# A change to a kernel

A Trainium2 kernel in Tile for eight cores. Each change is traced through the code before it is run; then its result is given, and at the end why.

## The inputs

From the reference program:

~~~python
kernel_name = 'mk_recurrent_d1_jaxref_r4_aa4fe6'
_drawn_inputs = setup_float32
def setup_float32(seed: int=0):
    np.random.seed(seed)
    _w = jnp.asarray
    def _L0_attn_setup():
        import jax, jax.numpy as jnp
        import numpy as np
        D_MODEL = 512
        N_HEADS = 16
        SEQ_LEN = 512
        BATCH = 2
        BIAS_MAX = 8.0
        def alibi_bias(n_heads, seq_len, dtype):
            pos = jnp.arange(1 - seq_len, 1, dtype=dtype)
            m = jnp.arange(1, n_heads + 1, dtype=dtype) * (BIAS_MAX / n_heads)
            slopes = 1.0 / 2.0 ** m
            return pos[None, :] * slopes[:, None]
        key = jax.random.key(0)
        k1, k2, k3 = jax.random.split(key, 3)
        s = 1.0 / np.sqrt(D_MODEL)
        x = jax.random.normal(k1, (BATCH, SEQ_LEN, D_MODEL), dtype=jnp.float32)
        Wqkv = jax.random.normal(k2, (3 * D_MODEL, D_MODEL), dtype=jnp.float32) * s
        b_qkv = jnp.zeros((3 * D_MODEL,), dtype=jnp.float32)
        Wout = jax.random.normal(k3, (D_MODEL, D_MODEL), dtype=jnp.float32) * s
        b_out = jnp.zeros((D_MODEL,), dtype=jnp.float32)
        return {'x': x, 'Wqkv': Wqkv, 'b_qkv': b_qkv, 'Wout': Wout, 'b_out': b_out}
    _L0_attn_in = _L0_attn_setup()
    def _L0_ffn_setup():
        import jax, jax.numpy as jnp
        import numpy as np
        DIM = 512
        HIDDEN = 2048
        NUM_EXPERTS = 2
        BATCH, SEQ = (4, 256)
        key = jax.random.key(0)
        k1, k2, k3, k4 = jax.random.split(key, 4)
        x = jax.random.normal(k1, (BATCH, SEQ, DIM), dtype=jnp.float32)
        w_router = jax.random.normal(k2, (NUM_EXPERTS, DIM), dtype=jnp.float32) * (1.0 / np.sqrt(DIM))
        w_fc = jax.random.normal(k3, (NUM_EXPERTS, HIDDEN, DIM), dtype=jnp.float32) * (1.0 / np.sqrt(DIM))
        w_proj = jax.random.normal(k4, (NUM_EXPERTS, DIM, HIDDEN), dtype=jnp.float32) * (1.0 / np.sqrt(HIDDEN))
        return {'x': x, 'w_router': w_router, 'w_fc': w_fc, 'w_proj': w_proj}
    _L0_ffn_in = _L0_ffn_setup()
    _d = {'L0_attn_x': _L0_attn_in['x'], 'L0_attn_Wqkv': _L0_attn_in['Wqkv'], 'L0_attn_b_qkv': _L0_attn_in['b_qkv'], 'L0_attn_Wout': _L0_attn_in['Wout'], 'L0_attn_b_out': _L0_attn_in['b_out'], 'L0_ffn_w_router': _L0_ffn_in['w_router'], 'L0_ffn_w_fc': _L0_ffn_in['w_fc'], 'L0_ffn_w_proj': _L0_ffn_in['w_proj']}
    _x0 = _d['L0_attn_x']
    _d['L0_attn_x'] = jax.random.normal(jax.random.fold_in(jax.random.key(0), 1), (8, 512, 512), dtype=_x0.dtype)
    del _x0
    return _d
def setup_float32(seed=0):
    import zlib
    import numpy as np
    out = dict(_drawn_inputs(seed))
    spreads = {'L0_attn_b_qkv': (0.0, 0.1), 'L0_attn_b_out': (0.0, 0.1)}
    factors = {}
    for name, (base, spread) in spreads.items():
        noise = np.random.default_rng([zlib.crc32(name.encode()), seed]).standard_normal(out[name].shape)
        drawn = base * np.exp(spread * noise) if base else spread * noise
        out[name] = jnp.asarray(drawn.astype(out[name].dtype))
    for name, factor in factors.items():
        out[name] = (out[name] * factor).astype(out[name].dtype)
    return out
def setup_inputs():
    return {k: jnp.asarray(v).astype(jnp.bfloat16) for k, v in setup_float32(0).items()}
~~~

## The kernel

This version passes the check below.

~~~python
import numpy as np
import concourse.bass as bass
from concourse import mybir
from concourse.kernels.custom_comms.operand import get_peer_info
from concourse.libnrt import PhysicalAddress
from concourse.replica_groups import logical_to_physical_core_id
BF = mybir.dt.bfloat16
F32 = mybir.dt.float32
F16 = mybir.dt.float16
I32 = mybir.dt.int32
ACT = mybir.ActivationFunctionType
ALU = mybir.AluOpType
AX = mybir.AxisListType
ET = mybir.EngineType
H = 16
NS = 576
def input_shard_spec():
    return {"L0_attn_x": (("core_a", "core_b", "hbm"), None, None)}
def _qwidth(h):
    return 128 if h < 2 else 256 if h < 5 else 512
def _exp_pieces():
    cols, table = {}, []
    for h in range(H):
        slope = 2.0 ** (-(h + 1) * 0.5)
        R = _qwidth(h)
        for kt in range(4):
            for a in range(0, 512, R):
                if a + R <= 128 * kt:
                    continue
                cols[h, kt, a] = len(table)
                k = 128 * kt + np.arange(128)
                table.append(slope * (k - (a + R / 2)))
    return cols, np.stack(table, 1).astype(np.float32)
EXP = {0: 0, 1: 0, 3: 1, 4: 1}
SLOT = {0: 0, 1: 128, 3: 320, 4: 448}
TBLK = {0: [0, 4], 1: [0, 1, 4, 3], 2: [0, 1, 4, 3], 3: [1, 3, 2]}
def kernel(tc, ins, outs):
    nc = tc.nc
    x, wqkv, bqkv = ins["L0_attn_x"], ins["L0_attn_Wqkv"], ins["L0_attn_b_qkv"]
    wout, bout = ins["L0_attn_Wout"], ins["L0_attn_b_out"]
    wr, wfc, wproj = ins["L0_ffn_w_router"], ins["L0_ffn_w_fc"], ins["L0_ffn_w_proj"]
    out = outs[0]
    V, S, G, PE = nc.vector, nc.scalar, nc.gpsimd, nc.tensor
    ecols, etab = _exp_pieces()
    NE = etab.shape[1]
    p = np.arange(128)
    tok = p[:, None] + 128 * np.arange(4)[None, :]
    blk = np.stack([p, 128 + p, 256 + p % 64, 320 + p, 448 + p], 1)
    thr = np.tile(64.0 * np.arange(9)[None, :], (128, 1))
    slopes = np.tile((2.0 ** (-0.5 * np.arange(1, 17)))[None, :], (128, 1))
    f32c = np.concatenate([etab, 575.0 - tok, blk, thr, slopes, np.tile(tok, (1, 4))], 1).astype(np.float32)
    f16c = np.concatenate([np.eye(128), (p[:, None] < p[None, :])], 1).astype(np.float16)
    f32d = nc.inline_tensor(f32c, name="f32c")
    f16d = nc.inline_tensor(f16c, name="f16c")
    from contextlib import ExitStack
    with ExitStack() as st:
        cst = st.enter_context(tc.sbuf_pool(name="cst", bufs=1))
        wrk = st.enter_context(tc.sbuf_pool(name="wrk", bufs=2))
        psum = st.enter_context(tc.psum_pool(name="psum", bufs=1))
        def ps(tag, bufs, dtype=F32, shape=(128, 512)):
            return psum.tile(list(shape), dtype, name=tag, tag=tag, bufs=bufs)
        x_sb = cst.tile([128, 4, 512], BF, name="x_sb")
        for t in range(4):
            (nc.sync if t % 2 == 0 else S).dma_start(out=x_sb[:, t, :], in_=x[0, t * 128 : (t + 1) * 128, :])
        fc = cst.tile([128, f32c.shape[1]], F32, name="fc")
        hc = cst.tile([128, f16c.shape[1]], F16, name="hc")
        bqk = cst.tile([8, 128], BF, name="bqk")
        wr2 = cst.tile([2, 512], BF, name="wr2")
        brow = cst.tile([1, 1024], BF, name="brow")
        idb = cst.tile([128, 128], BF, name="idb")
        pm = cst.tile([2, 128], BF, name="pm")
        ones16 = cst.tile([128, 128], F16, name="ones16")
        onesb = cst.tile([128, 128], BF, name="onesb")
        zrow = cst.tile([128, 512], BF, name="zrow")
        sched = tc.manual_schedule(engines={ET.PE, ET.Pool, ET.SP})
        sched.__enter__()
        G.dma_start(out=wr2[:], in_=wr[:, :])
        G.dma_start(out=bqk[:], in_=bqkv[0:1024].rearrange("(t p) -> t p", p=128))
        G.memset(pm[:], 1.0)
        G.affine_select(out=pm[:], in_=pm[:], pattern=[[0, 128]], compare_op=ALU.is_ge, fill=-1.0, base=0, channel_multiplier=-1)
        G.memset(idb[:], 1.0)
        G.affine_select(out=idb[:], in_=idb[:], pattern=[[1, 128]], compare_op=ALU.is_equal, fill=0.0, base=0, channel_multiplier=-1)
        G.dma_start(out=brow[:, 0:512], in_=bqkv[1024:1536].unsqueeze(0))
        G.dma_start(out=hc[:], in_=f16d[:, :])
        G.dma_start(out=fc[:], in_=f32d[:, :])
        G.dma_start(out=brow[:, 512:1024], in_=bout[:].unsqueeze(0))
        G.memset(onesb[:], 1.0)
        G.memset(ones16[:], 1.0)
        G.memset(zrow[:], 0.0)
        zrow4 = cst.tile([128, 512], BF, name="zrow4")
        G.memset(zrow4[:], 0.0)
        keep = cst.tile([128, 1], F32, name="keep")
        G.memset(keep[:], 1.0)
        ebias = fc[:, 0:NE]
        c575 = fc[:, NE : NE + 4]
        cblk = fc[:, NE + 4 : NE + 9]
        cthr = fc[:, NE + 9 : NE + 18]
        cslope = fc[:, NE + 18 : NE + 34]
        cqpos = fc[:, NE + 34 : NE + 50]
        id16 = hc[:, 0:128]
        tri16 = hc[:, 128:256]
        epst = cst.tile([128, 1], F32, name="epst")
        V.memset(epst[:], 1e-5)
        warm = cst.tile([128, 512], BF, name="warm")
        V.memset(warm[:], 0.0)
        wact = cst.tile([128, 1], F32, name="wact")
        S.activation(out=wact[:], in_=epst[:], func=ACT.Sqrt)
        woT = cst.tile([128, 4, 512], BF, name="woT")
        wfT = cst.tile([128, 2 * 4 * 2048], BF, name="wfT")
        wpT = cst.tile([128, 2 * 16 * 512], BF, name="wpT")
        xs = cst.tile([128, 4, NS], BF, name="xs")
        qT_all = cst.tile([128, 2048], BF, name="qT")
        kT_all = cst.tile([128, 2048], BF, name="kT")
        qT = [qT_all[:, g * 512 : g * 512 + 512] for g in range(4)]
        kT = [kT_all[:, g * 512 : g * 512 + 512] for g in range(4)]
        v_sb = cst.tile([128, 4, 512], BF, name="v_sb")
        s_sb = cst.tile([128, 4, 512], BF, name="s_sb")
        ctxT_all = cst.tile([128, 2048], BF, name="ctxT")
        ctxT = [ctxT_all[:, g * 512 : g * 512 + 512] for g in range(4)]
        pp_all = cst.tile([128, 5 * 512], BF, name="pp_all")
        ppT = [pp_all[:, b * 512 : b * 512 + 512] for b in range(5)]
        hw = cst.tile([128, 4], F32, name="hw")
        early = late = cst
        dpool = st.enter_context(tc.tile_pool(name="dram", bufs=1, space=bass.MemoryType.DRAM))
        xs_d = dpool.tile([NS, 512], BF, name="xs_d")
        y_d = dpool.tile([NS, 512], BF, name="y_d")
        r0 = cst.tile([128, 4096], BF, name="r0", tag="r0")
        r1 = cst.tile([128, 4096], BF, name="r1", tag="r1")
        wqT = [v.rearrange("p (k n) -> p k n", k=4) for v in (r0[:, 0:2048], r0[:, 2048:4096], r1[:, 0:2048])]
        xnTa = r1[:, 2048:4096].rearrange("p (k n) -> p k n", k=4)
        for i, a, b in ((0, 128, 256), (1, 128, 256), (2, 0, 512), (0, 256, 512), (1, 256, 512), (0, 0, 128), (1, 0, 128)):
            nc.sync.dma_start_transpose(out=wqT[i][:, :, a:b], in_=wqkv[i * 512 + a : i * 512 + b, :])
        wf4 = wfT[:].rearrange("p (e k n) -> p e k n", e=2, k=4)
        wp4 = wpT[:].rearrange("p (e j n) -> p e j n", e=2, j=16)
        wf8 = wfT[:].rearrange("p (e n) -> p e n", n=2048)
        def load_fc(e):
            for q in range(4):
                r = slice(q * 512, q * 512 + 512)
                nc.sync.dma_start_transpose(out=wf4[:, e, :, r], in_=wfc[e, r, :])
        def load_proj(e, qs=(0, 1, 2, 3)):
            for q in qs:
                r = slice(q * 512, q * 512 + 512)
                nc.sync.dma_start_transpose(out=wp4[:, e, q * 4 : q * 4 + 4, :], in_=wproj[e, :, r])
        load_fc(0)
        xn = early.tile([128, 4, 512], BF, name="xn")
        mv = early.tile([128, 4, 2], F32, name="mv")
        rstd = early.tile([128, 4], F32, name="rstd")
        for i in range(9):
            w = ps("av", 2)
            PE.matmul(w[:], lhsT=warm[:, 0:128], rhs=warm[:], start=True, stop=True)
        wdp = ps("s", 4)
        PE.matmul(wdp[:], lhsT=pm[:], rhs=wr2[:], start=True, stop=True)
        wd = wdp[:]
        bvb = cst.tile([128, 512], BF, name="bvb")
        bob = cst.tile([128, 512], BF, name="bob")
        bqkT = cst.tile([128, 8], F32, name="bqkT")
        def bn(t):
            st6 = wrk.tile([128, 6], F32, name="st6")
            V.bn_stats(out=st6[:], in_=x_sb[:, t, :])
            V.bn_aggr(out=mv[:, t, :], in_=st6[:])
            S.activation(out=rstd[:, t : t + 1], in_=mv[:, t, 1:2], func=ACT.Sqrt, bias=epst[:])
        m3 = early.tile([128, 2], F32, name="m3")
        ms3 = early.tile([128, 2], F32, name="ms3")
        def sum3():
            junk = wrk.tile([128, 512], BF, name="lr")
            S.activation(out=junk[:], in_=x_sb[:, 3, :], func=ACT.Copy, accum_out=m3[:, 0:1])
        def square3():
            S.activation(out=ms3[:, 0:1], in_=m3[:, 0:1], func=ACT.Copy, scale=-1.0 / 512)
            junk = wrk.tile([128, 512], BF, name="lr")
            S.activation(out=junk[:], in_=x_sb[:, 3, :], func=ACT.Square, bias=ms3[:, 0:1], accum_out=ms3[:, 1:2])
            S.activation(out=rstd[:, 3:4], in_=ms3[:, 1:2], func=ACT.Sqrt, scale=1.0 / 512, bias=epst[:])
        def center(t):
            return (mv[:, t, 0:1], ALU.subtract) if t < 3 else (ms3[:, 0:1], ALU.add)
        tps = {}
        def router(t):
            junk = wrk.tile([128, 512], F32, name="th")
            V.scalar_tensor_tensor(
                out=junk[:], in0=x_sb[:, t, :], scalar=center(t)[0], in1=wd[:], op0=center(t)[1], op1=ALU.mult,
                accum_out=dl[:, t : t + 1],
            )
        def norm(t):
            V.reciprocal(out=rstd[:, t : t + 1], in_=rstd[:, t : t + 1])
            V.tensor_scalar(
                out=xn[:, t, :], in0=x_sb[:, t, :], scalar1=center(t)[0], scalar2=rstd[:, t : t + 1],
                op0=center(t)[1], op1=ALU.mult,
            )
            tps[t] = tp = ps("hp", 2, BF) if t < 2 else ps("s", 4, BF)
            for k in range(4):
                PE.transpose(tp[:, k * 128 : (k + 1) * 128], xn[:, t, k * 128 : (k + 1) * 128], idb[:])
            for i in range((2, 1, 0, 0)[t]):
                w = ps("av", 2)
                PE.matmul(w[:], lhsT=warm[:, 0:128], rhs=warm[:], start=True, stop=True)
            if t == 1:
                bps = ps("av", 2, BF)
                PE.transpose(bps[:, 0:8], bqk[:], idb[0:8, 0:8])
                bb = ps("av", 2)
                PE.matmul(bb[:], lhsT=onesb[0:1, :], rhs=brow[:, 0:512], start=True, stop=True)
                biases.extend((bps, bb))
        biases = []
        def tcopy(t):
            src, dst = tps[t][:].rearrange("p (k q) -> p k q", k=4), xnTa[:, :, t * 128 : (t + 1) * 128]
            S.copy(out=dst, in_=src)
        dl = early.tile([128, 4], F32, name="dl")
        e0 = early.tile([128, 4], F16, name="e0")
        ne0 = early.tile([128, 4], F32, name="ne0")
        sc = early.tile([128, 5], F32, name="sc")
        sci = early.tile([128, 5], I32, name="sci")
        eoi = cst.tile([128, 10], I32, name="eoi")
        sc16 = early.tile([128, 4], F16, name="sc16")
        dn = early.tile([128, 2], F32, name="dn")
        dfirst = tc.manual_schedule(engines={ET.DVE})
        dfirst.__enter__()
        with tc.manual_schedule(engines={ET.Activation}):
            bn(0)
            sum3()
            bn(1)
            square3()
            norm(0)
            bn(2)
            tcopy(0)
            norm(1)
            tcopy(1)
            norm(2)
            tcopy(2)
            norm(3)
            tcopy(3)
            V.tensor_copy(out=bqkT[:], in_=biases[0][:, 0:8])
            for t in range(4):
                router(t)
            S.preload_act_table_set("natural_log_exp_and_others")
            S.copy(out=bvb[:], in_=biases[1][:])
            V.tensor_tensor(out=dl[:], in0=dl[:], in1=rstd[:], op=ALU.mult)
            V.tensor_scalar(out=e0[:], in0=dl[:], scalar1=0.0, scalar2=None, op0=ALU.is_ge)
            V.tensor_scalar(out=ne0[:], in0=dl[:], scalar1=0.0, scalar2=None, op0=ALU.is_lt)
            V.tensor_tensor(out=sc[:, 0:4], in0=ne0[:], in1=c575, op=ALU.mult)
        def val(t):
            a = ps("av", 2)
            for k in range(4):
                PE.matmul(a[:], lhsT=xnTa[:, k, t * 128 : (t + 1) * 128], rhs=wqT[2][:, k, :], start=k == 0, stop=k == 3)
            V.tensor_tensor(out=v_sb[:, t, :], in0=a[:], in1=bvb[:], op=ALU.add)
        def qk(g, parts=(0, 1)):
            for which in parts:
                dst = (qT, kT)[which]
                a = ps("hp", 2)
                o = g * 128
                for k in range(4):
                    PE.matmul(a[:], lhsT=wqT[which][:, k, o : o + 128], rhs=xnTa[:, k, :], start=k == 0, stop=k == 3)
                bc = bqkT[:, which * 4 + g : which * 4 + g + 1]
                if g == 1:
                    S.activation(out=dst[g], in_=a[:], func=ACT.Identity, bias=bc)
                else:
                    V.tensor_scalar(out=dst[g], in0=a[:], scalar1=bc, scalar2=None, op0=ALU.add)
        def reload():
            nc.sync.dma_start(out=wfT[:, 0:8192], in_=wfT[:, bass.ds(emid * 8192, 8192)])
            nc.sync.dma_start(out=wpT[:, 0:8192], in_=wpT[:, bass.ds(emid * 8192, 8192)])
        scale = 32.0 ** -0.5
        fsum = cst.tile([128, 10], F32, name="fsum")
        pts = {}
        later = []
        def do_later(n):
            for f, c in later[:n]:
                f(c)
            del later[:n]
        def scores(g, kt):
            q0 = 128 * kt
            pt = late.tile([128, 4, 512 - q0], BF, name=f"pt{kt}", bufs=2)
            sps = [ps("s", 4) for i in range(4)]
            for i in range(4):
                r = slice(32 * i, 32 * i + 32)
                PE.matmul(sps[i][:, q0:512], lhsT=kT[g][r, q0 : q0 + 128], rhs=qT[g][r, q0:512], start=True, stop=True)
            for i in range(4):
                h = 4 * g + i
                R = _qwidth(h)
                for a in range(0, 512, R):
                    lo, hi = max(a, q0), a + R
                    if hi <= lo:
                        continue
                    c = ecols[h, kt, a]
                    S.activation(
                        out=pt[:, i, lo - q0 : hi - q0], in_=sps[i][:, lo:hi], func=ACT.Exp, bias=ebias[:, c : c + 1], scale=scale
                    )
            G.affine_select(
                out=pt[:, :, 0:128], in_=pt[:, :, 0:128], pattern=[[0, 4], [1, 128]], compare_op=ALU.is_ge, fill=0.0,
                base=0, channel_multiplier=-1,
            )
            pts[g, kt] = pt
        def av(g):
            dp = ps("s", 4) if g == 3 else ps("av", 2)
            cp = ps("av", 2)
            for kt in range(4):
                for i in range(4):
                    r = slice(32 * i, 32 * i + 32)
                    PE.matmul(dp[r, 128 * kt : 512], lhsT=onesb[:, 0:32], rhs=pts[g, kt][:, i, :], start=kt == 0, stop=kt == 3, tile_position=(0, 32 * i))
            for kt in range(4):
                for i in range(4):
                    h = 4 * g + i
                    r = slice(32 * i, 32 * i + 32)
                    PE.matmul(cp[r, 128 * kt : 512], lhsT=v_sb[:, kt, h * 32 : h * 32 + 32], rhs=pts[g, kt][:, i, :], start=kt == 0, stop=kt == 3, tile_position=(0, 32 * i))
            dsb = wrk.tile([128, 512], F32, name="dsb")
            if g:
                S.activation(out=dsb[:], in_=dp[:], func=ACT.Ln)
                rd = wrk.tile([128, 512], F32, name="csb")
                S.activation(out=rd[:], in_=dsb[:], func=ACT.Exp, scale=-1.0, accum_out=fsum[:, g : g + 1])
                def check(c):
                    junk = wrk.tile([128, 512], BF, name="u")
                    V.tensor_scalar(
                        out=junk[:], in0=dsb[:], scalar1=43.0, scalar2=0.0, op0=ALU.is_lt, op1=ALU.add, accum_out=fsum[:, 4 + g : 5 + g]
                    )
                def divide(c):
                    V.tensor_tensor(out=ctxT[g], in0=cp[:], in1=rd[:], op=ALU.mult)
                later.extend([(check, 0), (divide, 0)])
                return
            csb = wrk.tile([128, 512], F32, name="csb")
            S.activation(out=dsb[:], in_=dp[:], func=ACT.Copy, accum_out=fsum[:, g : g + 1])
            S.copy(out=csb[:], in_=cp[:])
            def piece(c):
                r = slice(c * 128, c * 128 + 128)
                V.reciprocal(out=dsb[:, r], in_=dsb[:, r])
            def divide(c):
                G.tensor_tensor(out=ctxT[g], in0=csb[:], in1=dsb[:], op=ALU.mult)
            def total(c):
                junk = wrk.tile([128, 512], BF, name="u")
                S.activation(out=junk[:], in_=dsb[:], func=ACT.Copy, accum_out=fsum[:, 4 + g : 5 + g])
            later.extend((piece, c) for c in range(4))
            later.extend([(total, 0), (divide, 0)])
        def exact_attention():
            iok = wrk.tile([128, 512], F32, name="th")
            G.iota(iok[:], pattern=[[1, 512]], base=0, channel_multiplier=0, allow_small_or_imprecise_dtypes=True)
            with tc.For_i(0, 16, 1) as n:
                if True:
                    g = n // 4
                    kst = wrk.tile([128, 512], BF, name="lr", tag="lr")
                    V.tensor_copy(out=kst[:], in_=kT_all[:, bass.ds(g * 512, 512)])
                    vst = wrk.tile([128, 4, 128], BF, name="lm", tag="lm")
                    V.tensor_copy(out=vst[:], in_=v_sb[:, :, bass.ds(g * 128, 128)])
                    slp = wrk.tile([128, 4], F32, name="slp")
                    V.tensor_copy(out=slp[:], in_=cslope[:, bass.ds(g * 4, 4)])
                    qst = wrk.tile([128, 128], BF, name="qst")
                    V.tensor_copy(out=qst[:], in_=qT_all[:, bass.ds(n * 128, 128)])
                    qp = wrk.tile([128, 1], F32, name="qp")
                    V.tensor_copy(out=qp[:], in_=cqpos[:, bass.ds(n, 1)])
                    cp = ps("s", 4)
                    for i in range(4):
                        r = slice(32 * i, 32 * i + 32)
                        sp = ps("hp", 2)
                        PE.matmul(sp[:], lhsT=qst[r, :], rhs=kst[r, :], start=True, stop=True)
                        bt = wrk.tile([128, 512], F32, name="dsb")
                        V.tensor_scalar(out=bt[:], in0=iok[:], scalar1=qp[:], scalar2=-1e30, op0=ALU.is_gt, op1=ALU.mult)
                        V.scalar_tensor_tensor(out=bt[:], in0=iok[:], scalar=slp[:, i : i + 1], in1=bt[:], op0=ALU.mult, op1=ALU.add)
                        V.scalar_tensor_tensor(out=bt[:], in0=sp[:], scalar=scale, in1=bt[:], op0=ALU.mult, op1=ALU.add)
                        nm = wrk.tile([128, 1], F32, name="nm")
                        V.tensor_reduce(out=nm[:], in_=bt[:], axis=AX.X, op=ALU.max)
                        V.tensor_scalar(out=nm[:], in0=nm[:], scalar1=-1.0, scalar2=None, op0=ALU.mult)
                        den = wrk.tile([128, 1], F32, name="den")
                        S.activation(out=bt[:], in_=bt[:], func=ACT.Exp, bias=nm[:], accum_out=den[:])
                        V.reciprocal(out=den[:], in_=den[:])
                        pn = wrk.tile([128, 512], BF, name="u")
                        V.tensor_scalar(out=pn[:], in0=bt[:], scalar1=den[:], scalar2=None, op0=ALU.mult)
                        tp = ps("hp", 2, BF)
                        for kt in range(4):
                            PE.transpose(tp[:, kt * 128 : kt * 128 + 128], pn[:, kt * 128 : kt * 128 + 128], idb[:])
                        pT = wrk.tile([128, 512], BF, name="pT")
                        S.copy(out=pT[:], in_=tp[:])
                        for kt in range(4):
                            PE.matmul(
                                cp[r, 0:128], lhsT=vst[:, kt, r], rhs=pT[:, kt * 128 : kt * 128 + 128],
                                start=kt == 0, stop=kt == 3, tile_position=(0, 32 * i),
                            )
                    V.tensor_copy(out=ctxT_all[:, bass.ds(n * 128, 128)], in_=cp[:, 0:128])
        def outproj(t):
            a = ps("s", 4)
            for g in range(4):
                PE.matmul(a[:], lhsT=ctxT[g][:, t * 128 : (t + 1) * 128], rhs=woT[:, g, :], start=g == 0, stop=g == 3)
            V.tensor_tensor(out=s_sb[:, t, :], in0=a[:], in1=bob[:], op=ALU.add)
        def slots():
            rp = ps("av", 2)
            for t in range(4):
                for tt in range(t + 1):
                    PE.matmul(
                        rp[:, t : t + 1], lhsT=tri16 if tt == t else ones16[:], rhs=e0[:, tt : tt + 1], start=tt == 0, stop=tt == t
                    )
            for tt in range(4):
                PE.matmul(rp[:, 4:5], lhsT=ones16[:], rhs=e0[:, tt : tt + 1], start=tt == 0, stop=tt == 3)
            for tt in range(3):
                PE.matmul(rp[:, 5:6], lhsT=ones16[:], rhs=e0[:, tt : tt + 1], start=tt == 0, stop=tt == 2)
            V.tensor_tensor(out=sc[:, 0:4], in0=sc[:, 0:4], in1=rp[:, 0:4], op=ALU.add)
            V.tensor_tensor(out=sc[:, 4:5], in0=cblk[:, 0:1], in1=rp[:, 4:5], op=ALU.add)
            V.tensor_copy(out=sci[:], in_=sc[:])
            eo = early.tile([128, 9], F32, name="eo")
            V.tensor_scalar(out=eo[:], in0=cthr, scalar1=rp[:, 4:5], scalar2=4.0, op0=ALU.is_ge, op1=ALU.mult)
            V.tensor_copy(out=eoi[:, 0:9], in_=eo[:])
            V.tensor_scalar(out=eoi[:, 9:10], in0=cthr[:, 4:5], scalar1=rp[:, 4:5], scalar2=None, op0=ALU.is_ge)
            V.tensor_scalar(out=dn[:, 0:1], in0=rp[:, 4:5], scalar1=256.0, scalar2=None, op0=ALU.subtract)
            V.tensor_scalar(out=dn[:, 1:2], in0=rp[:, 5:6], scalar1=192.0, scalar2=None, op0=ALU.subtract)
            V.tensor_tensor(out=dn[:], in0=dn[:], in1=dn[:], op=ALU.mult)
            V.tensor_scalar(out=fsum[:, 8:10], in0=dn[:], scalar1=4096.5, scalar2=1e30, op0=ALU.is_gt, op1=ALU.mult)
            V.tensor_copy(out=sc16[:], in_=sc[:, 0:4])
            scat = []
            for t in range(5):
                scat.append(G.indirect_dma_start(
                    out=xs_d[:, :], out_offset=bass.IndirectOffsetOnAxis(ap=sci[0 : 128 if t < 4 else 64, t : t + 1], axis=0),
                    in_=xn[:, t, :] if t < 4 else zrow[0:64, :], in_offset=None,
                ))
            for i in range(5):
                for j in range(i):
                    tc.declare_no_dep(scat[i].ins, scat[j].ins, reason="every slot is written once")
        def weights():
            ab = early.tile([128, 4], F32, name="ab")
            V.tensor_scalar(out=ab[:], in0=dl[:], scalar1=-1.0, scalar2=None, op0=ALU.mult)
            V.tensor_tensor(out=ab[:], in0=ab[:], in1=dl[:], op=ALU.min)
            S.activation(out=ab[:], in_=ab[:], func=ACT.Exp)
            V.tensor_scalar(out=ab[:], in0=ab[:], scalar1=1.0, scalar2=None, op0=ALU.add)
            V.reciprocal(out=hw[:], in_=ab[:])
        qk(1)
        slots()
        weights()
        dfirst.__exit__(None, None, None)
        val(0)
        scores(1, 0)
        qk(2, (0,))
        val(1)
        val(2)
        scores(1, 1)
        qk(2, (1,))
        bb = ps("av", 2)
        PE.matmul(bb[:], lhsT=onesb[0:1, :], rhs=brow[:, 512:1024], start=True, stop=True)
        S.copy(out=bob[:], in_=bb[:])
        scores(1, 2)
        val(3)
        qk(3, (0,))
        scores(1, 3)
        qk(3, (1,))
        scores(2, 0)
        qk(0)
        scores(2, 1)
        nc.sync.dma_start_transpose(out=xs[:, :, :], in_=xs_d[:, :])
        load_proj(0)
        load_fc(1)
        load_proj(1)
        nc.sync.dma_start_transpose(out=woT[:, :, :], in_=wout[:, :])
        emid = nc.values_load(
            eoi[0:1, 9:10], engines=[ET.SP], min_val=0, max_val=1, skip_runtime_bounds_check_because="a comparison result",
        )
        scb = early.tile([128, 4, 128], F16, name="scb")
        G.tensor_copy(out=scb[:], in_=sc16[:].unsqueeze(2).to_broadcast([128, 4, 128]))
        def unpermuter():
            srp = ps("av", 2)
            for t in range(4):
                PE.matmul(srp[:, t * 128 : (t + 1) * 128], lhsT=scb[:, t, :], rhs=id16, start=True, stop=True)
            srow = early.tile([128, 512], F16, name="srow")
            V.tensor_copy(out=srow[:], in_=srp[:])
            for b in range(5):
                V.tensor_scalar(out=ppT[b], in0=srow[:], scalar1=cblk[:, b : b + 1], scalar2=None, op0=ALU.is_equal)
        big = cst
        recv = []
        for i in range(4):
            rt = cst.tile([128, 4096 if i < 2 else 3584], BF, name=f"r{i}", tag=f"r{i}")[:, 0:3584]
            a = 0
            for n in (512,) if i < 3 else (256, 256):
                recv.append(rt[:, 7 * a : 7 * (a + n)].rearrange("p (r d) -> p r d", r=7))
                a += n
        ysb, asb, yps = {}, {}, {}
        y_all = late.tile([128, 5 * 512], BF, name="y_all")
        for b in range(5):
            ysb[b] = y_all[:, b * 512 : b * 512 + 512]
        def fcg(b, jg):
            if jg == 0:
                asb[b] = late.tile([128, 16, 128], BF, name="a_sb", bufs=2)
            hp = ps("hp", 2)
            for jj in range(4):
                j = jg * 4 + jj
                for k in range(4):
                    PE.matmul(
                        hp[:, jj * 128 : (jj + 1) * 128], lhsT=wf4[:, EXP[b], k, j * 128 : (j + 1) * 128],
                        rhs=xs[:, k, SLOT[b] : SLOT[b] + 128], start=k == 0, stop=k == 3,
                    )
            hv = hp[:].rearrange("p (j q) -> p j q", j=4)
            lr = wrk.tile([128, 4, 128], BF, name="lr")
            lm = wrk.tile([128, 4, 128], BF, name="lm")
            if b == 3 or (b == 4 and jg > 1):
                S.activation(out=lr[:], in_=hv, func=ACT.Abs, scale=0.5)
            else:
                V.tensor_scalar(out=lr[:], in0=hv, scalar1=0.5, scalar2=None, op0=ALU.mult)
            V.tensor_tensor(out=lm[:], in0=hv, in1=lr[:], op=ALU.max)
            eng = G if b < 2 or (b == 4 and jg < 1) else V
            eng.tensor_tensor(out=asb[b][:, jg * 4 : jg * 4 + 4, :], in0=lm[:], in1=lm[:], op=ALU.mult)
            do_later(1)
        def proj(b, j0, j1):
            if j0 == 0:
                yps[b] = ps("av", 2)
            yp = yps[b]
            do_later(2)
            for j in range(j0, j1):
                PE.matmul(yp[:], lhsT=asb[b][:, j, :], rhs=wp4[:, EXP[b], j, :], start=j == 0, stop=j == 15)
            if j1 == 16:
                if b < 3:
                    V.tensor_copy(out=ysb[b][:], in_=yp[:])
                elif b == 3:
                    outcome(b)
        def outcome(b):
            V.scalar_tensor_tensor(
                out=ysb[b][:], in0=yps[b][:], scalar=keep[:], in1=zrow[:] if b == 3 else zrow4[:], op0=ALU.mult, op1=ALU.add
            )
        def mid_fc(m):
            hp = ps("hp", 2)
            for k in range(4):
                for q in range(2):
                    PE.matmul(
                        hp[64 * q : 64 * q + 64, :], lhsT=xs[:, k, 256:320], rhs=wf4[:, 0, k, (2 * m + q) * 512 : (2 * m + q + 1) * 512],
                        start=k == 0, stop=k == 3, tile_position=(0, 64 * q),
                    )
            lr = wrk.tile([128, 512], BF, name="lr")
            lm = wrk.tile([128, 512], BF, name="lm")
            S.activation(out=lr[:], in_=hp[:], func=ACT.Abs, scale=0.5)
            V.tensor_tensor(out=lm[:], in0=hp[:], in1=lr[:], op=ALU.max)
            if m:
                V.tensor_tensor(out=a2m[:, m, :], in0=lm[:], in1=lm[:], op=ALU.mult)
            else:
                S.activation(out=a2m[:, m, :], in_=lm[:], func=ACT.Square)
        def mid_turn(m):
            tp = ps("hp", 2, BF)
            for c in range(4):
                PE.transpose(tp[:, c * 128 : c * 128 + 128], a2m[:, m, c * 128 : c * 128 + 128], idb[:])
            if m:
                V.tensor_copy(out=atm[:, 512:1024], in_=tp[:])
            else:
                S.copy(out=atm[:, 0:512], in_=tp[:])
        a2m = xn[:, 0:2, :]
        atm = xn[:, 2:4, :].rearrange("p a b -> p (a b)")
        def mid_proj(c0, c1, half=None):
            if half != 1:
                yps[2, c0] = ps("av", 2)
            yp = yps[2, c0]
            for n in range(8) if half is None else range(half * 4, half * 4 + 4):
                m, c = divmod(n, 4)
                for q in range(2):
                    PE.matmul(
                        yp[64 * q : 64 * q + 64, 0 : c1 - c0], lhsT=atm[:, n * 128 + q * 64 : n * 128 + q * 64 + 64],
                        rhs=wp4[:, 0, (2 * m + q) * 4 + c, c0:c1], start=n == 0, stop=n == 7, tile_position=(0, 64 * q),
                    )
            if half == 0:
                return
            if c0:
                S.copy(out=ysb[2][:, c0:c1], in_=yp[:, 0 : c1 - c0])
            else:
                V.tensor_copy(out=ysb[2][:, c0:c1], in_=yp[:, 0 : c1 - c0])
        def exact_experts():
            with tc.For_i(0, 16, 1) as j:
                for proj_w in (False, True):
                    wn = wrk.tile([128, 4, 128], BF, name="lm")
                    if proj_w:
                        src = wproj[0, :, bass.ds(j * 128, 128)].rearrange("(c p) n -> p c n", p=128)
                    else:
                        src = wfc[0, bass.ds(j * 128, 128), :].rearrange("p (c n) -> p c n", c=4)
                    nc.sync.dma_start(out=wn[:], in_=src)
                    tp = ps("hp", 2, BF)
                    for c in range(4):
                        PE.transpose(tp[:, c * 128 : c * 128 + 128], wn[:, c, :], idb[:])
                    if proj_w:
                        S.copy(out=wpT[:, bass.ds(j * 512, 512)], in_=tp[:])
                    else:
                        S.copy(out=wf4[:, 0, :, bass.ds(j * 128, 128)], in_=tp[:].rearrange("p (c n) -> p c n", c=4))
            with tc.For_i(0, 9, 1) as i:
                eh = wrk.tile([128, 1], I32, name="eh")
                V.tensor_copy(out=eh[:], in_=eoi[:, bass.ds(i, 1)])
                eo = nc.values_load(
                    eh[0:1, 0:1], engines=[ET.DVE], min_val=0, max_val=4, skip_runtime_bounds_check_because="a comparison result times 4",
                )
                xh = wrk.tile([128, 4, 64], BF, name="u")
                V.tensor_copy(out=xh[:], in_=xs[:, :, bass.ds(i * 64, 64)])
                yac = wrk.tile([64, 512], F32, name="csb")
                V.memset(yac[:], 0.0)
                with tc.For_i(0, 16, 1) as j:
                    wk = wrk.tile([128, 4, 128], BF, name="lr")
                    V.tensor_copy(out=wk[:], in_=wf8[:, bass.ds(eo, 4), bass.ds(j * 128, 128)])
                    wj = wrk.tile([128, 512], BF, name="pT")
                    V.tensor_copy(out=wj[:], in_=wpT[:, bass.ds(eo * 2048 + j * 512, 512)])
                    hp = ps("hp", 2)
                    for k in range(4):
                        PE.matmul(hp[:, 0:64], lhsT=wk[:, k, :], rhs=xh[:, k, :], start=k == 0, stop=k == 3)
                    lm = wrk.tile([128, 2, 64], F32, name="lm")
                    V.tensor_scalar(out=lm[:, 0, :], in0=hp[:, 0:64], scalar1=0.5, scalar2=None, op0=ALU.mult)
                    V.tensor_tensor(out=lm[:, 1, :], in0=hp[:, 0:64], in1=lm[:, 0, :], op=ALU.max)
                    a = wrk.tile([128, 64], BF, name="qst")
                    V.tensor_tensor(out=a[:], in0=lm[:, 1, :], in1=lm[:, 1, :], op=ALU.mult)
                    yf = ps("s", 4)
                    PE.matmul(yf[0:64, :], lhsT=a[:], rhs=wj[:], start=True, stop=True)
                    V.tensor_tensor(out=yac[:], in0=yf[0:64, :], in1=yac[:], op=ALU.add)
                yh = wrk.tile([64, 512], BF, name="th")
                V.tensor_copy(out=yh[:], in_=yac[:])
                nc.sync.dma_start(out=y_d[bass.ds(i * 64, 64), :], in_=yh[:])
            V.memset(pp_all[:], 0.0)
            V.memset(keep[:], 0.0)
            for t, b, dst in ((0, 0, ysb[0]), (1, 4, zrow4[:]), (2, 3, zrow[:]), (3, 1, ysb[1])):
                G.indirect_dma_start(
                    out=dst, out_offset=None, in_=y_d[:, :], in_offset=bass.IndirectOffsetOnAxis(ap=sci[:, t : t + 1], axis=0),
                )
                V.tensor_copy(out=ppT[b][:, t * 128 : t * 128 + 128], in_=idb[:])
        ot = {}
        def gate(gp, t, c0, c1, o):
            u = wrk.tile([128, 512], BF, name="u")[:, 0 : c1 - c0]
            S.activation(out=u, in_=gp[:, c0:c1], func=ACT.Silu, scale=hw[:, t : t + 1])
            V.tensor_tensor(out=u, in0=u, in1=s_sb[:, t, c0:c1], op=ALU.mult)
            V.tensor_tensor(out=o, in0=u, in1=x_sb[:, t, c0:c1], op=ALU.add)
        def unperm(gp, t, blocks, first, last, c0=0, c1=512):
            for n, b in enumerate(blocks):
                PE.matmul(
                    gp[:, c0:c1], lhsT=ppT[b][:, t * 128 : (t + 1) * 128], rhs=ysb[b][:, c0:c1],
                    start=first and n == 0, stop=last and n == len(blocks) - 1,
                )
        def combine(t, gp=None):
            if gp is None:
                gp = ps("s", 4)
                unperm(gp, t, TBLK[t], True, True)
            else:
                unperm(gp, t, TBLK[t][-1:], False, True)
            ot[t] = late.tile([128, 512], BF, name=f"o{t}")
            gate(gp, t, 0, 512, ot[t][:])
        dsched = tc.manual_schedule(engines={ET.DVE})
        dsched.__enter__()
        fcg(0, 0)
        av(1)
        fcg(0, 1)
        scores(2, 2)
        fcg(0, 2)
        scores(2, 3)
        fcg(0, 3)
        scores(0, 0)
        fcg(1, 0)
        av(2)
        fcg(1, 1)
        scores(0, 1)
        proj(0, 0, 8)
        fcg(1, 2)
        scores(0, 2)
        proj(0, 8, 16)
        scores(0, 3)
        fcg(1, 3)
        scores(3, 0)
        fcg(4, 0)
        av(0)
        scores(3, 1)
        unpermuter()
        proj(1, 0, 8)
        fcg(4, 1)
        scores(3, 2)
        proj(1, 8, 16)
        scores(3, 3)
        reload()
        fcg(4, 2)
        av(3)
        pid = nc.sync.partition_id()
        with tc.collective(replica_groups=[list(range(8))], shared_outs=recv, sems=5) as cc:
            def send(i):
                for arm in tc.SwitchCoreId([ET.Pool], n=128):
                    rank = arm.logical % 8
                    base = arm.logical - rank
                    if rank == 0:
                        total = 0
                        for r in range(1, 8):
                            src = PhysicalAddress.from_phys(logical_to_physical_core_id(base + r, arm.node_id_4), node_id=arm.node_id_4)
                            total += bin(get_peer_info(src, arm.pa).peer_dma_mask).count("1")
                        cc.wait_entry_barrier(synchronizes=[recv[i]])
                        cc.wait_inc(cc.sems[i], total, acquire=[recv[i]])
                    else:
                        dst = PhysicalAddress.from_phys(logical_to_physical_core_id(base, arm.node_id_4), node_id=arm.node_id_4)
                        pi = get_peer_info(arm.pa, dst)
                        cc.remote_dma(
                            recv[i][:, rank - 1], ot[i][:], remote_sem=cc.sems[i], pid=pi.peer_pid,
                            routing_id=pi.peer_routing_id, dma_engine_mask=pi.peer_dma_mask,
                        )
            part = [(0, 0, 512), (1, 0, 512), (2, 0, 512), (3, 0, 256), (3, 256, 512)]
            def store(*turns):
                with tc.If(pid == 0):
                    for n, pieces in enumerate(turns):
                        for i in pieces:
                            t, c0, c1 = part[i]
                            r = slice(t * 128, t * 128 + 128)
                            if n % 2 == 0:
                                nc.sync.dma_start(out=out[0, r, c0:c1], in_=ot[i][:])
                            else:
                                nc.sync.dma_start(out=out[1:8, r, c0:c1].rearrange("r p d -> p r d"), in_=recv[i])
            do_later(len(later))
            V.tensor_scalar(out=fsum[:, 5:8], in0=fsum[:, 5:8], scalar1=511.5, scalar2=1e30, op0=ALU.is_lt, op1=ALU.mult)
            V.tensor_scalar(out=fsum[:, 1:4], in0=fsum[:, 1:4], scalar1=1e7, scalar2=None, op0=ALU.mult)
            fok = cst.tile([128, 10], F32, name="fok")
            fcnt = cst.tile([128, 1], F32, name="fcnt")
            V.tensor_scalar(out=fok[:], in0=fsum[:], scalar1=1e25, scalar2=0.0, op0=ALU.is_lt, op1=ALU.add, accum_out=fcnt[:])
            fcg(4, 3)
            fc16 = cst.tile([128, 1], F16, name="fc16")
            V.tensor_copy(out=fc16[:], in_=fcnt[:])
            fcg(3, 0)
            proj(4, 0, 8)
            fp = ps("s", 4)
            PE.matmul(fp[:, 0:1], lhsT=ones16[:], rhs=fc16[:], start=True, stop=True)
            flag = cst.tile([128, 1], I32, name="flag")
            V.tensor_copy(out=flag[:], in_=fp[:, 0:1])
            fcg(3, 1)
            proj(4, 8, 16)
            good = nc.values_load(
                flag[0:1, 0:1], min_val=0, max_val=1280, skip_runtime_bounds_check_because="a count of at most 1280",
            )
            with tc.If(good < 1280):
                exact_experts()
                exact_attention()
            outcome(4)
            fcg(3, 2)
            outproj(0)
            fcg(3, 3)
            combine(0)
            outproj(1)
            send(0)
            proj(3, 0, 16)
            store([0], [0])
            gp, t = {}, 3
            gp[1] = ps("s", 4)
            unperm(gp[1], 1, TBLK[1][:-1], True, False)
            mid_fc(0)
            combine(1, gp[1])
            send(1)
            outproj(2)
            combine(2)
            send(2)
            store([1], [1])
            mid_fc(1)
            mid_turn(0)
            outproj(3)
            for c in (0, 256):
                gp[c] = ps("s", 4)
                unperm(gp[c], t, TBLK[t][:-1], True, False, c, c + 256)
                ot[3 + c // 256] = late.tile([128, 256], BF, name=f"o{3 + c // 256}")
            mid_turn(1)
            def last(i, c):
                unperm(gp[c], t, TBLK[t][-1:], False, True, c, c + 256)
                gate(gp[c], t, c, c + 256, ot[i][:])
                send(i)
            mid_proj(0, 256)
            mid_proj(256, 512, 0)
            last(3, 0)
            mid_proj(256, 512, 1)
            last(4, 256)
            store([2], [2], [3], [3], [4], [4])
        dsched.__exit__(None, None, None)
        sched.__exit__(None, None, None)
~~~

## The check

Each version is built for the chip and then run in the instruction-level simulator with its race detector on. The run must end, and the outputs must be finite and agree with the reference within bounds. A version can fail by a data race, a semaphore race, a deadlock, NaN or inf, wrong values, a read of memory that it has not written, or a refusal by the build. The simulator fills memory that was never written with NaN and refuses most reads of bytes that still belong to an earlier tile. Tile gives a tile its slot at its first write; tiles of one tag take their slots in the order in which the code first writes them, while other ready work may be reordered; a deadlock over slots is found when the kernel is built. The race detector takes semaphore waits and drains, with what follows from them, as order. Queue order serves between TensorE's matmuls and transposes, except in the row-tile case below; on another engine it does not order a compute instruction's write after an earlier compute instruction's read, whatever the distance. It also counts as data races, when nothing orders them, two engines on one PSUM bank and 32-partition quadrant, reads included; two matmuls from different row tiles of one tiling mode into one bank and quadrant; and two Pool instructions in which different Q7 cores both read or both write the same 16 partitions, the cores being counted from each operand's start partition. A wait on an engine's compute instruction covers its earlier compute instructions. Most reads of SBUF or PSUM bytes last written under another tensor's name are refused, padding included.

## Change 1, to the kernel above

~~~diff
--- before.py
+++ after.py
@@ -33,7 +33,8 @@
     return cols, np.stack(table, 1).astype(np.float32)
 EXP = {0: 0, 1: 0, 3: 1, 4: 1}
 SLOT = {0: 0, 1: 128, 3: 320, 4: 448}
-TBLK = {0: [0, 4], 1: [0, 1, 4, 3], 2: [0, 1, 4, 3], 3: [1, 3, 2]}
+TBLK = {0: [0, 4], 1: [0, 4, 5], 2: [5, 1, 3], 3: [1, 3, 2]}
+HALVES = {1: (1, 3), 2: (4, 0)}
 def kernel(tc, ins, outs):
     nc = tc.nc
     x, wqkv, bqkv = ins["L0_attn_x"], ins["L0_attn_Wqkv"], ins["L0_attn_b_qkv"]
@@ -117,7 +118,10 @@
         s_sb = cst.tile([128, 4, 512], BF, name="s_sb")
         ctxT_all = cst.tile([128, 2048], BF, name="ctxT")
         ctxT = [ctxT_all[:, g * 512 : g * 512 + 512] for g in range(4)]
-        pp_all = cst.tile([128, 5 * 512], BF, name="pp_all")
+        pp_all = cst.tile([128, 5 * 512 + 256], BF, name="pp_all")
+        pph = {t: pp_all[:, 2432 + t * 128 : 2560 + t * 128] for t in (1, 2)}
+        yh_all = cst.tile([128, 1024], BF, name="yh_all")
+        yhs = {t: yh_all[:, t * 512 - 512 : t * 512] for t in (1, 2)}
         ppT = [pp_all[:, b * 512 : b * 512 + 512] for b in range(5)]
         hw = cst.tile([128, 4], F32, name="hw")
         early = late = cst
@@ -187,7 +191,7 @@
             tps[t] = tp = ps("hp", 2, BF) if t < 2 else ps("s", 4, BF)
             for k in range(4):
                 PE.transpose(tp[:, k * 128 : (k + 1) * 128], xn[:, t, k * 128 : (k + 1) * 128], idb[:])
-            for i in range((2, 1, 0, 0)[t]):
+            for i in range((2, 0, 0, 0)[t]):
                 w = ps("av", 2)
                 PE.matmul(w[:], lhsT=warm[:, 0:128], rhs=warm[:], start=True, stop=True)
             if t == 1:
@@ -207,7 +211,7 @@
         sci = early.tile([128, 5], I32, name="sci")
         eoi = cst.tile([128, 10], I32, name="eoi")
         sc16 = early.tile([128, 4], F16, name="sc16")
-        dn = early.tile([128, 2], F32, name="dn")
+        dn = early.tile([128, 3], F32, name="dn")
         dfirst = tc.manual_schedule(engines={ET.DVE})
         dfirst.__enter__()
         with tc.manual_schedule(engines={ET.Activation}):
@@ -254,7 +258,7 @@
             nc.sync.dma_start(out=wfT[:, 0:8192], in_=wfT[:, bass.ds(emid * 8192, 8192)])
             nc.sync.dma_start(out=wpT[:, 0:8192], in_=wpT[:, bass.ds(emid * 8192, 8192)])
         scale = 32.0 ** -0.5
-        fsum = cst.tile([128, 10], F32, name="fsum")
+        fsum = cst.tile([128, 11], F32, name="fsum")
         pts = {}
         later = []
         def do_later(n):
@@ -285,7 +289,7 @@
             )
             pts[g, kt] = pt
         def av(g):
-            dp = ps("s", 4) if g == 3 else ps("av", 2)
+            dp = ps("s", 4) if g in (0, 2, 3) else ps("av", 2)
             cp = ps("av", 2)
             for kt in range(4):
                 for i in range(4):
@@ -383,6 +387,8 @@
                 PE.matmul(rp[:, 4:5], lhsT=ones16[:], rhs=e0[:, tt : tt + 1], start=tt == 0, stop=tt == 3)
             for tt in range(3):
                 PE.matmul(rp[:, 5:6], lhsT=ones16[:], rhs=e0[:, tt : tt + 1], start=tt == 0, stop=tt == 2)
+            for tt in range(2):
+                PE.matmul(rp[:, 6:7], lhsT=ones16[:], rhs=e0[:, tt : tt + 1], start=tt == 0, stop=tt == 1)
             V.tensor_tensor(out=sc[:, 0:4], in0=sc[:, 0:4], in1=rp[:, 0:4], op=ALU.add)
             V.tensor_tensor(out=sc[:, 4:5], in0=cblk[:, 0:1], in1=rp[:, 4:5], op=ALU.add)
             V.tensor_copy(out=sci[:], in_=sc[:])
@@ -392,8 +398,9 @@
             V.tensor_scalar(out=eoi[:, 9:10], in0=cthr[:, 4:5], scalar1=rp[:, 4:5], scalar2=None, op0=ALU.is_ge)
             V.tensor_scalar(out=dn[:, 0:1], in0=rp[:, 4:5], scalar1=256.0, scalar2=None, op0=ALU.subtract)
             V.tensor_scalar(out=dn[:, 1:2], in0=rp[:, 5:6], scalar1=192.0, scalar2=None, op0=ALU.subtract)
+            V.tensor_scalar(out=dn[:, 2:3], in0=rp[:, 6:7], scalar1=128.0, scalar2=None, op0=ALU.subtract)
             V.tensor_tensor(out=dn[:], in0=dn[:], in1=dn[:], op=ALU.mult)
-            V.tensor_scalar(out=fsum[:, 8:10], in0=dn[:], scalar1=4096.5, scalar2=1e30, op0=ALU.is_gt, op1=ALU.mult)
+            V.tensor_scalar(out=fsum[:, 8:11], in0=dn[:], scalar1=4096.5, scalar2=1e30, op0=ALU.is_gt, op1=ALU.mult)
             V.tensor_copy(out=sc16[:], in_=sc[:, 0:4])
             scat = []
             for t in range(5):
@@ -424,7 +431,7 @@
         qk(2, (1,))
         bb = ps("av", 2)
         PE.matmul(bb[:], lhsT=onesb[0:1, :], rhs=brow[:, 512:1024], start=True, stop=True)
-        S.copy(out=bob[:], in_=bb[:])
+        V.tensor_copy(out=bob[:], in_=bb[:])
         scores(1, 2)
         val(3)
         qk(3, (0,))
@@ -497,6 +504,7 @@
                     V.tensor_copy(out=ysb[b][:], in_=yp[:])
                 elif b == 3:
                     outcome(b)
+                    V.tensor_copy(out=yhs[1][64:128, :], in_=ysb[3][64:128, :])
         def outcome(b):
             V.scalar_tensor_tensor(
                 out=ysb[b][:], in0=yps[b][:], scalar=keep[:], in1=zrow[:] if b == 3 else zrow4[:], op0=ALU.mult, op1=ALU.add
@@ -604,8 +612,9 @@
             V.tensor_tensor(out=o, in0=u, in1=x_sb[:, t, c0:c1], op=ALU.add)
         def unperm(gp, t, blocks, first, last, c0=0, c1=512):
             for n, b in enumerate(blocks):
+                pp, y = (pph[t], yhs[t]) if b == 5 else (ppT[b][:, t * 128 : (t + 1) * 128], ysb[b])
                 PE.matmul(
-                    gp[:, c0:c1], lhsT=ppT[b][:, t * 128 : (t + 1) * 128], rhs=ysb[b][:, c0:c1],
+                    gp[:, c0:c1], lhsT=pp, rhs=y[:, c0:c1],
                     start=first and n == 0, stop=last and n == len(blocks) - 1,
                 )
         def combine(t, gp=None):
@@ -649,6 +658,12 @@
         reload()
         fcg(4, 2)
         av(3)
+        for t in (1, 2):
+            for q in range(2):
+                r, b = slice(64 * q, 64 * q + 64), HALVES[t][q]
+                G.tensor_copy(out=pph[t][r, :], in_=ppT[b][r, t * 128 : t * 128 + 128])
+                if b < 2:
+                    G.tensor_copy(out=yhs[t][r, :], in_=ysb[b][r, :])
         pid = nc.sync.partition_id()
         with tc.collective(replica_groups=[list(range(8))], shared_outs=recv, sems=5) as cc:
             def send(i):
@@ -683,7 +698,7 @@
             do_later(len(later))
             V.tensor_scalar(out=fsum[:, 5:8], in0=fsum[:, 5:8], scalar1=511.5, scalar2=1e30, op0=ALU.is_lt, op1=ALU.mult)
             V.tensor_scalar(out=fsum[:, 1:4], in0=fsum[:, 1:4], scalar1=1e7, scalar2=None, op0=ALU.mult)
-            fok = cst.tile([128, 10], F32, name="fok")
+            fok = cst.tile([128, 11], F32, name="fok")
             fcnt = cst.tile([128, 1], F32, name="fcnt")
             V.tensor_scalar(out=fok[:], in0=fsum[:], scalar1=1e25, scalar2=0.0, op0=ALU.is_lt, op1=ALU.add, accum_out=fcnt[:])
             fcg(4, 3)
@@ -698,12 +713,13 @@
             fcg(3, 1)
             proj(4, 8, 16)
             good = nc.values_load(
-                flag[0:1, 0:1], min_val=0, max_val=1280, skip_runtime_bounds_check_because="a count of at most 1280",
+                flag[0:1, 0:1], min_val=0, max_val=1408, skip_runtime_bounds_check_because="a count of at most 1408",
             )
-            with tc.If(good < 1280):
+            with tc.If(good < 1408):
                 exact_experts()
                 exact_attention()
             outcome(4)
+            G.tensor_copy(out=yhs[2][0:64, :], in_=ysb[4][0:64, :])
             fcg(3, 2)
             outproj(0)
             fcg(3, 3)
~~~

### Trace

1. The diff, hunk by hunk.
- `TBLK`/`HALVES`: new block lists for token tiles 1 and 2; index 5 is a block of two halves.
- `pp_all` grows from 2560 to 2816 bf16 columns; `pph` gives two 128-column slices of it; `yh_all` is a new [128, 1024] bf16 tile in `cst`, with `yhs` slices.
- `norm`: one warm matmul on PSUM tag "av" is removed.
- `dn` goes from 2 to 3 columns; `fsum` and `fok` from 10 to 11.
- `av(g)`: `dp` for g = 0 and 2 moves from tag "av" to tag "s".
- `slots`: two matmuls into `rp[:, 6:7]`, plus the third `dn` column.
- `bob` copy moves from S to V.
- `proj`: a V copy of `ysb[3][64:128]` into `yhs[1]`.
- `unperm`: selects `pph`/`yhs` for b = 5.
- Six Pool copies after `av(3)`.
- The count limit becomes 1408.
- One Pool copy after `outcome(4)`.

2. Indices. For t = 1, `2432 + t * 128` gives 2560:2688; for t = 2, 2688:2816. The last equals the new width. `yhs` takes 0:512 and 512:1024. All are inside their tiles.

3. Do the new block lists cover every token? Expert 0 fills slots upward; expert 1 fills downward from 575. Let c2 and c3 be the expert 0 counts over 256 and 384 tokens. The tests bound c2 to 64..192 and c3 to 128..256. Tile 1, expert 0: slots at most 191, so block 0 and rows 0:64 of block 1. Expert 1: at most 192 ranks, so slots 384..575, block 4 and rows 64:128 of block 3. `HALVES[1] = (1, 3)` matches. Tile 2, expert 0: slots 64..255, so rows 64:128 of block 0 and all of block 1. Expert 1: slots 320..511, so block 3 and rows 0:64 of block 4. `HALVES[2] = (4, 0)` matches.

4. The count. `fok` has 11 columns by 128 partitions, 1408, matching `good < 1408`. On the exact path, `V.memset(pp_all[:], 0.0)` also zeroes `pph`; the identities sit on blocks 0, 4, 3 and 1 for tiles 0 to 3, and each is still in its list. The halves then contribute zero times a finite value.

5. `rp[:, 6:7]`: does its start flag break another group? The PSUM page says `first_mm` clears the bits of the bank but not the data. The earlier groups in `rp` are complete by then, so their sums stay. Closed.

6. PSUM slots. `dp` for g = 2 falls between `scores(0, 0)` and `scores(0, 1)` on tag "s". Its slot needs the Exp reads of `scores(0, 0)`, which depend only on earlier PE work. `cp` of av(2) is released by `divide`, run by `do_later(2)` before the first matmul of `proj(0, 0, 8)`. av(0) is followed by `srp` and `yps[1]`; their earlier holders are read by `divide(2)`, the `ysb[0]` copy and `S.copy(out=csb...)`. No cycle appears. Removing one warm tile only shifts the rotation, and `rp` takes the slot that the `bqkT` copy releases.

7. Who writes the new tiles before they are read? `combine(1, gp[1])` reads all 128 rows of `yhs[1]`: rows 0:64 from the Pool copy of `ysb[1]`, rows 64:128 from the V copy in `proj(3, 0, 16)`, which stands earlier. `combine(2)` reads `yhs[2]`: rows 64:128 from `ysb[0]`, rows 0:64 from the copy after `outcome(4)`. `pph` rows come from `ppT`, written by `unpermuter()`. Every row is written first.

8. Pool copies that start at partition 64. `G.tensor_copy(out=pph[1][64:128])` uses cores 0 to 3 on partitions 64..127, counting from the start partition. The `divide(0)` tensor_tensor, run by `fcg(4, 2)`, is an earlier Pool instruction on 128 partitions, where cores 4 to 7 read and write those partitions. The copy's data come from DVE, and no printed dependency joins it to that Pool instruction. The Trainium skill's GPSIMD page says consecutive Pool instructions are no barrier between cores. The bytes differ, but the check's wording counts shared partitions. This is a possible race unless the builder adds a wait.

9. Space. The growth is 512 + 2048 bytes per partition. Adding up what stands before the change, in bytes:
- x_sb 4096, fc (82 + 50 columns) 528, hc 512, bqk 256, wr2 1024, brow 2048, four 256-byte tiles 1024, zrow and zrow4 2048, warm 1024: 12560.
- woT 4096, wfT 32768, wpT 32768, xs 4608: running 86800.
- qT, kT, v_sb, s_sb, ctxT 20480: 107280. pp_all 5120: 112400.
- r0, r1 8192 each and r2, r3 7168 each: 143120.
- xn 4096, bvb and bob 2048, scb and srow 2048: 151312.
- y_all 5120, a_sb 2 x 4096, pt 2 x 10240, o0..o4 4096: 189200.
- wrk, two slots each: lr 1024, th 2048, dsb 2048, csb 2048, u 1024, lm 1024, qst 256, pT 1024, in all 10496 x 2 = 20992: 210192.
- Small tiles: about 500 bytes unpadded, about 1300 if each is padded to 32 bytes: 210.7 to 211.5 thousand.

10. The limit. The SBUF page gives 224 KiB active less 16 KiB of DMA scratch, about 208 KiB or 212992 bytes. The earlier version fits with roughly 1500 to 2300 bytes left. Adding 2560 gives about 213250 to 214050, over by about 260 to 1060 bytes. Does any removed tile give space back? The diff removes no SBUF tile: the dropped warm matmul and the moved `dp` are PSUM. Does a tag already share the new bytes? `yh_all` has its own name in `cst`, hence its own slot, and `pp_all` simply widens. The suspicion stands, with the margin depending on the approximate limit.

11. Remaining operands. The `bob` copy reads fp32 PSUM on V and writes SBUF, which is legal. The Pool copies touch SBUF only. The V copy keeps partition 64 on both sides.

12. Weighing. The routing, counts, slots and first writes hold. Two faults remain. The space overflow is met at build, before any run, and rests on a sum over all printed tiles. The Pool core overlap of step 8 would be met only in simulation. The forecast is that the build refuses for lack of SBUF space; the uncertainty lies in the exact usable limit.

Verdict before the run: the build refuses it (chance of passing: 23 in 100).

### Result

The version was refused by the build.

~~~text
ValueError: Not enough space for pool "wrk" with 20.875 kb per partition, max_allocated=0 in MemoryType.SB. There was 19.6875 kb per partition left
Pool allocated at kernel.py:80
~~~

## Trying a fix

Steps 9 and 10 found it: "wrk" needs 20.875 kb and 19.6875 kb is left, 1216 bytes short, after `yh_all` and the wider `pp_all` added 2560. Lending `yh_all` the 2048 bytes of dead `brow` supplies that. Step 8's Pool copies from partition 64 move to DVE.

~~~diff
--- before.py
+++ after.py
@@ -68,5 +68,5 @@
         bqk = cst.tile([8, 128], BF, name="bqk")
         wr2 = cst.tile([2, 512], BF, name="wr2")
-        brow = cst.tile([1, 1024], BF, name="brow")
+        brow = cst.tile([1, 1024], BF, name="brow", tag="brow")
         idb = cst.tile([128, 128], BF, name="idb")
         pm = cst.tile([2, 128], BF, name="pm")
@@ -121,6 +121,4 @@
         pp_all = cst.tile([128, 5 * 512 + 256], BF, name="pp_all")
         pph = {t: pp_all[:, 2432 + t * 128 : 2560 + t * 128] for t in (1, 2)}
-        yh_all = cst.tile([128, 1024], BF, name="yh_all")
-        yhs = {t: yh_all[:, t * 512 - 512 : t * 512] for t in (1, 2)}
         ppT = [pp_all[:, b * 512 : b * 512 + 512] for b in range(5)]
         hw = cst.tile([128, 4], F32, name="hw")
@@ -659,10 +657,13 @@
         fcg(4, 2)
         av(3)
+        yh_all = cst.tile([128, 1024], BF, name="yh_all", tag="brow")
+        yhs = {t: yh_all[:, t * 512 - 512 : t * 512] for t in (1, 2)}
         for t in (1, 2):
             for q in range(2):
                 r, b = slice(64 * q, 64 * q + 64), HALVES[t][q]
-                G.tensor_copy(out=pph[t][r, :], in_=ppT[b][r, t * 128 : t * 128 + 128])
+                eng = V if q else G
+                eng.tensor_copy(out=pph[t][r, :], in_=ppT[b][r, t * 128 : t * 128 + 128])
                 if b < 2:
-                    G.tensor_copy(out=yhs[t][r, :], in_=ysb[b][r, :])
+                    eng.tensor_copy(out=yhs[t][r, :], in_=ysb[b][r, :])
         pid = nc.sync.partition_id()
         with tc.collective(replica_groups=[list(range(8))], shared_outs=recv, sems=5) as cc:
~~~

Sharing the `brow` slot returns 2048 bytes against 1216 missing, so 832 stay free. The last reader of `brow` is the `bob` matmul, long before `yh_all` is first written, so no slot cycle should arise. The remaining Pool copies start at partition 0, where each core keeps its own partitions. The chief risk is a PSUM slot deadlock or a race that the space refusal hid; the slot orders recounted for "av" and "s" show none. Chance of passing: 80 in 100.

The patched version passed the check.

The run confirms that the space now suffices and that `yh_all` can follow `brow` in one slot; the patched version was not run on a chip. The patch cures the fault and keeps the block lists. It gives up Pool for three copies from partition 64, a move that no run tested alone. `scb` and `srow`, 1024 bytes each and last read in `unpermuter`, could have lent their bytes instead, had `yh_all` been split into two tiles of 1024 bytes, one for each slot.

## Why change 1 failed

The deciding rule, that all pools open at the same time must together fit in one SBUF partition, comes from the message; the Trainium skill's SBUF page gives about 208 KiB usable. A one-row tile such as `brow` costs its full row on all 128 partitions, so its slot is large enough for a full tile.

Before the change `wrk` fitted with 1344 bytes to spare. `dn`, `fsum` and `fok` grew only inside their 32-byte steps of padding.

On a chip. The build refuses this version, so no program exists and nothing reaches a chip.

The trace in hindsight. Steps 9 and 10 decided it, by the real cause.

Step 9's sum is sound: its `wrk` part of 20992 plus 384 for the padded small tags is the build's own figure, 21376 bytes. Step 10 is false in "roughly 1500 to 2300 bytes left": the true spare was 1344. It is also false in "over by about 260 to 1060 bytes": the shortage is 1216. It rested on the approximate 208 KiB limit, as it said.

Step 8 named a possible second fault and left open whether the builder adds a wait. The refused version was never simulated, and the patched version moves those copies to DVE, so neither run tests it. Step 12's "Two faults remain" says more than the runs bear out: they show only the space fault.

To carry over. When a change adds or widens tiles in a nearly full SBUF, add up every pool open at the same time in padded bytes per partition, counting a one-row tile at its full free size, and compare the growth with the space left.
